# A change to a kernel

A Trainium2 kernel in raw Bass. Each change is traced through the code before it is run; then its result is given, and at the end why.

## The inputs

From the reference program:

~~~python
kernel_name = 'mk_early_fusion_d2_tok_img512_r4_8cd5a3'
~~~

The reference program's inputs, by name, type and shape:

~~~text
x: float32 [16, 112, 112, 3]
txt: float32 [16, 77, 128]
L0_tok_conv_w: float32 [16, 16, 15, 128]
L0_tok_conv_b: float32 [128]
L0_tok_gamma: float32 [128]
L0_tok_beta: float32 [128]
L0_tok_dense_w: float32 [128, 128]
L0_tok_dense_b: float32 [128]
L0_attn_in_proj_w: float32 [384, 128]
L0_attn_in_proj_b: float32 [384]
L0_attn_out_proj_w: float32 [128, 128]
L0_attn_out_proj_b: float32 [128]
L0_attn_t: float32 [8]
L0_ffn_Wr: float32 [128, 4]
L0_ffn_br: float32 [4]
L0_ffn_Wgate: float32 [4, 128, 4]
L0_ffn_bgate: float32 [4, 4]
L0_ffn_W1: float32 [16, 128, 512]
L0_ffn_W3: float32 [16, 128, 512]
L0_ffn_W2: float32 [16, 512, 128]
L1_attn_Wx0: float32 [128, 1280]
L1_attn_Wh0: float32 [256, 1280]
L1_attn_b0: float32 [1280]
L1_attn_Wx1: float32 [256, 1280]
L1_attn_Wh1: float32 [256, 1280]
L1_attn_b1: float32 [1280]
L1_attn_Wfc: float32 [256, 128]
L1_attn_bfc: float32 [128]
L1_ffn_W1: float32 [8, 128, 256]
L1_ffn_b1: float32 [8, 256]
L1_ffn_W2: float32 [8, 256, 128]
L1_ffn_b2: float32 [8, 128]
L1_ffn_Wg: float32 [128, 8]
L1_ffn_bg: float32 [8]
~~~

## The kernel

This version passes the check below. Parts that the changes do not touch are left out, as marked.

~~~python
import math
from contextlib import ExitStack
import concourse.bass as bass
from concourse import mybir
F32 = mybir.dt.float32
F32R = mybir.dt.float32r
BF16 = mybir.dt.bfloat16
F16 = mybir.dt.float16
I32 = mybir.dt.int32
ALU = mybir.AluOpType
ACT = mybir.ActivationFunctionType
AX = mybir.AxisListType.X
P = 128
BATCH, SIDE, COLORS = 16, 112, 3
PATCH = 16
GRID = SIDE // PATCH
WIDE = PATCH + 2
WORDS = 77
PATCHES = GRID * GRID
SEQ = PATCHES + WORDS
TOKENS = SEQ * BATCH
NBLK = 4
BLK = TOKENS // NBLK
TILES = TOKENS // SEQ
D = 128
ROWS2 = 2 * WIDE * COLORS
RCH = WIDE // 2
EMB = PATCHES * BATCH
EBLK = EMB // 2
SHIFTS = 5
HEADS, HD = 8, 16
HALF = HEADS // 2
PAD = P // HALF
E0, GROUPS, H0 = 16, 4, 512
C0 = H0 // P
W0 = 3 * H0
E1, H1 = 8, 256
C1 = H1 // P
F0 = 2 * H1
RH = 256
KH = RH // P
GCH = 5 * RH // P
GP = GCH * P
GW = GCH * BATCH
# ... lines 45 to 50 stand in the diff
W_SCALE = 64.0
ROUND = 4
LAG = 3
HID_SCALE = 4.0
PICKS = 4
PAIRS = PICKS * TOKENS
NT = (PAIRS + E0 * (P - 1)) // P
COMBOS = PICKS * TILES
XW2 = 2 * D
XG, LOOK = 7, 5
YR = 4
DOWN_LAG = 3
WHOLE = float(3 << 22)
NT1 = (TOKENS + E1 * (P - 1)) // P
XR = XW2 // 2 + 8
F_ROW = 2 * F0
X1_LOADS = (0, 1, 3, 7, 12, 17, NT1)
CONV_B, GAMMA, BETA, DENSE_B, OUT_B, FC_B, QKV_B = 0, 1, 2, 3, 4, 5, 6
FB1 = QKV_B + 6
NCOLS = FB1 + E1 * C1
C_ID, C_DIST, C_SEL = 0, P, P + SEQ
C_PRI = C_SEL + GW
NCONST = C_PRI + E1
K_ID, K_BEFORE, K_ALL, K_COUNT = 0, P, P + SEQ, P + 2 * SEQ
NCONST16 = K_COUNT + P
N_TOK, N_DUMP, N_KROW, N_COUNT, N_AHEAD = 0, TILES, TILES + NT, TILES + NT + PICKS * NT, TILES + NT + PICKS * NT + P
NNUM = N_AHEAD + SEQ
def build(nc, taps_in, patches_in, txt_in, cols_in, const_in, dense_in, qkvw_in, outw_in, heads_in, w0_in,
          route_in, routeb_in, rec_in, recb_in, fcw_in, f_in, fb2_in, fg_in, fgb_in, out):
    x_dram = nc.dram_tensor("x_scratch", (TOKENS, XW2), F16, kind="Internal").ap()
    y_dram = nc.dram_tensor("y_scratch", (PAIRS + NT * P, D), F32, kind="Internal").ap()
    xs_dram = nc.dram_tensor("x1_scratch", (NT1 * P, XR), F32, kind="Internal").ap()
    y1_dram = nc.dram_tensor("y1_scratch", (TOKENS + NT1 * P, D), F32, kind="Internal").ap()
    with ExitStack() as ctx:
        SBUF_AT, SBUF_END = 16512, 229344
        top = [SBUF_AT]
        def sb(name, shape, dt=F32, at=None):
            here = top[0] if at is None else at
            size = math.prod(shape[1:]) * (2 if dt == F16 else 4)
            if at is None:
                top[0] = here + (size + 31) // 32 * 32
            assert here + size <= SBUF_END, name
            return nc.alloc_sbuf_tensor_at(name, shape, dt, offset=here)
        sems = {}
        def sg(name):
            if name not in sems:
                sems[name] = ctx.enter_context(nc.semaphore(name))
            return sems[name]
        def reach(eng, name, value):
            if not isinstance(value, int) or value > 0:
                eng.wait_ge(sg(name), value)
        def settle(eng):
            eng.wait_ge(sg("filled"), 5)
        low_banks = [ctx.enter_context(nc.psum_tensor(f"bank{i}", [P, 512], F32)) for i in range(4)]
        quad = ctx.enter_context(nc.psum_tensor("quad", [P, 4, 512], F32))
        bank = [b[:, :] for b in low_banks] + [quad[:, i, :] for i in range(4)]
        stream = sb("stream", [P, TOKENS])
        xn = sb("xn", [P, TOKENS])
        mean_mat = sb("mean_mat", [P, P])
        cols = sb("cols", [P, NCOLS])
        const = sb("const", [P, NCONST])
        eps = sb("eps", [P, 3])
        half_mean = sb("half_mean", [P, 2, 32])
        spread_row = sb("spread_row", [P, 2, P])
        warm = sb("warm", [P, 1])
        one = sb("one", [P, 1])
        ident = const[:, C_ID:C_ID + P]
        const16 = sb("const16", [P, NCONST16], F16)
        numbers = sb("numbers", [P, NNUM])
        W0_AT = top[0]
        w0s = sb("w0s", [P, E0 * 2 * W0], F16)
        POST = E0 * W0
        post = sb("post", [P, POST], F32, at=W0_AT)
        AREA_AT = top[0]
        AREA = (SBUF_END - AREA_AT) // 32 * 8
        area = sb("area", [P, AREA])
        def region(start, end=AREA, over=area):
            at = [start]
            def view(words, parts=P):
                a = over[0:parts, at[0]:at[0] + words]
                at[0] += words
                assert at[0] <= end, (at[0], end)
                return a
            return view, at
        view, at = region(0)
        sq = view(NBLK * BLK).rearrange("p (u n) -> p u n", u=NBLK)
        STAGE = at[0]
# ... lines 138 to 142 left out
        LOADED = AREA - (6 * P + 2 * P + 4 * HEADS)
        assert at[0] <= LOADED
        view, at = region(LOADED)
# ... lines 146 to 148 left out
        view, at = region(STAGE + 2 * W0, LOADED)
# ... lines 150 to 160 left out
        view, at = region(STAGE)
        REC_AT = at[0]
        rec_w = view(7 * 2 * GP // 2).bitcast(F16).rearrange("p (w s n) -> p w s n", w=7, s=2)
        X16_AT = at[0]
# ... lines 165 to 186 left out
        PAIR_AT = at[0]
        late_raw = area[:, REC_AT:REC_AT + 4 * W0].rearrange("p (u n) -> p u n", u=4)
        view, at = region(REC_AT + 4 * W0, X16_AT)
        tile_hot = view(COMBOS * NT // 2, SEQ).bitcast(F16).rearrange("p (c n) -> p c n", c=COMBOS)
        view, at = region(PAIR_AT)
# ... lines 192 to 194 left out
        view, at = region(PAIR_AT)
# ... lines 196 to 205 left out
        view, at = region(0, POST, post)
        hist = view(KH * TOKENS).rearrange("p (t n) -> p t n", t=SEQ)
        xcur = view(2 * PAIR * 2 * BATCH // 2).bitcast(F16).rearrange("p (q n) -> p q n", q=2)
        xcur_parts = xcur.rearrange("p q (t g b) -> p q t g b", t=PAIR, g=2)
        hpair0 = view(2 * KH * PAIR * 2 * BATCH // 2).bitcast(F16).rearrange(
            "p (q k s g b) -> p q k s g b", q=2, k=KH, s=PAIR, g=2)
        hpair1 = view(2 * KH * 2 * BATCH // 2).bitcast(F16).rearrange("p (u k g b) -> p u k g b", u=2, k=KH, g=2)
        pre = view(2 * GW).rearrange("p (l n) -> p l n", l=2)
        gates = view(2 * 7 * SW).rearrange("p (l n) -> p l n", l=2)
        prod = view(2 * 2 * SW).rearrange("p (l n) -> p l n", l=2)
        tanh_c = view(2 * SW).rearrange("p (l n) -> p l n", l=2)
        out_h = view(2 * SW).rearrange("p (l n) -> p l n", l=2)
        hfull = view(2 * 4 * SW).rearrange("p (l u n) -> p l u n", l=2, u=4)
        bias_cast = view(2 * 3 * P // 2).bitcast(BF16).rearrange("p (l s n) -> p l s n", l=2, s=3)
        bias_part = view(2 * P // 2).bitcast(BF16).rearrange("p (l n) -> p l n", l=2)
        bias_sel = view(PAIR * GW // 2).bitcast(BF16)
        fc_w = view(KH * D).rearrange("p (k n) -> p k n", k=KH)
        fg_w = view(E1)
        fg_b = view(E1, SEQ)
        Y_AT = at[0]
        view, at = region(Y_AT, POST, post)
        y_all = view(COMBOS * D, SEQ).rearrange("p (t k d) -> p t k d", k=PICKS, t=TILES)
        mixed = view(TILES * D, SEQ).rearrange("p (t d) -> p t d", t=TILES)
        view, at = region(X16_AT)
# ... lines 230 to 235 left out
        view, at = region(Y_AT, POST, post)
# ... lines 237 to 246 left out
        view, at = region(REC_AT)
# ... lines 248 to 262 left out
        assert at[0] <= X16_AT
        view, at = region(0, POST, post)
# ... lines 265 to 284 left out
        def norm_pe(pe, tag, src, banks, wait, between=lambda: None):
            n = len(src)
            for j in range(n):
                wait(pe, j)
                pe.matmul(banks[j][:, 0:src[j].shape[1]], mean_mat[:, :], src[j], start=True, stop=True
                          ).then_inc(sg("mean"), 1)
            pe.wait_ge(sg("spread_row"), SPREAD_ROWS)
            for j in range(n):
                variance_of(pe, tag, j, src[j].shape[1] // 2, banks[n])
            between()
            pe.wait_ge(sg("inverted"), STAGES[tag] + AGAIN[tag])
            for j in range(n):
                scale_of(pe, j, src[j].shape[1] // 2, banks[j])
# ... lines 298 to 303 left out
        def scale_of(pe, j, width, out):
            part = slice(32 * j, 32 * j + 32)
            for h in range(2):
                ins = pe.matmul(out[:, h * width:(h + 1) * width], spread_row[part, h, :],
                                sq[part, 0, 0:width], start=True, stop=True)
# ... lines 309 to 321 left out
        def norm_dve(dve, tag, src, dst, banks, between=lambda: None, ahead=lambda: None):
            n = len(dst)
            for j in range(n):
                dve.wait_ge(sg("mean"), NORM[tag] + j + 1)
                dve.tensor_tensor(dst[j], src[j], banks[j][:, 0:src[j].shape[1]], ALU.subtract
# ... lines 327 to 332 left out
            for j in range(n):
                dve.wait_ge(sg("scale_ps"), NORM[tag] + AGAIN[tag] + j + 1)
                dve.tensor_tensor(dst[j], dst[j], banks[j][:, 0:src[j].shape[1]], ALU.mult).then_inc(sg("normed"), 1)
# ... lines 336 to 340 left out
        EARLY = 6
        W_FETCHES = [len(range(u, E0, EARLY)) for u in range(EARLY)]
        NUMBERS = 5 + PICKS
        def number(at, n, parts=P):
            return numbers[0:parts, at:at + n]
        def w_raw(e):
            if e >= 2 * EARLY:
                return late_raw[:, e - 2 * EARLY, :]
            at = E0 - EARLY + e % EARLY
            return w0s[:, at * 2 * W0:(at + 1) * 2 * W0].bitcast(F32)
# ... lines 351 to 360 left out
        def w_high(act, e):
# ... lines 362 to 364 left out
            act.activation(w_half(e, 0), w_raw(e), ACT.Copy, scale=W_SCALE).then_inc(sg("w_high"), 1)
            if e in LOW_POOL:
                act.activation(w_raw(e), w_raw(e), ACT.Copy, scale=W_SCALE).then_inc(sg("w_scaled"), 1)
# ... lines 368 to 388 left out
        def tok_pool(pool):
# ... lines 390 to 399 left out
            def count(at, n, step, base, per_row):
                pool.iota(numbers[:, at:at + n], [[step, n]], base=base, channel_multiplier=per_row,
                          allow_small_or_imprecise_dtypes=True).then_inc(sg("numbers"), 1)
            count(N_TOK, TILES, SEQ, 1, 1)
            count(N_DUMP, NT, P, PAIRS + 1, 1)
# ... lines 405 to 407 left out
            count(N_COUNT, P, 1, 0, 0)
            count(N_AHEAD, SEQ, 1, 0, -1)
# ... lines 410 to 488 left out
        def here(m, first, last):
            return not isinstance(m, int) or first <= m <= last
        def at_image(t, b):
            return t[:, :, b] if isinstance(b, int) else t[:, :, bass.ds(b, 1)].rearrange("p t b -> p (t b)")
# ... lines 493 to 503 left out
        def att_pool(pool):
            normed(pool, "ln1")
            def gather(m, u):
                if here(m, 2, BATCH):
# ... lines 508 to 511 left out
            def step(m, u):
                if here(m, 0, BATCH - 2):
                    gather(m + 1, u + 1)
                if here(m, 1, BATCH):
# ... lines 516 to 519 left out
                if here(m, 2, BATCH + 1):
# ... lines 521 to 525 left out
        def att_pe(pe):
# ... lines 527 to 531 left out
            def step(m, u):
                project, weigh = here(m, 0, BATCH - 1), here(m, 3, BATCH + 2)
                w = (u - 3) % ROUND
                if here(m, 1, BATCH):
                    pe.wait_ge(sg("qk"), m)
                    pe.wait_ge(sg("vb"), m)
                    if here(m, 2, BATCH):
# ... lines 539 to 549 left out
                if weigh:
                    pe.wait_ge(sg("soft0"), m - 2)
                    pe.wait_ge(sg("soft1"), m - 2)
                    for a in range(2):
                        if here(m, 4, BATCH + 2):
# ... lines 555 to 564 left out
                if weigh:
                    if here(m, 4, BATCH + 2):
# ... lines 567 to 582 left out
        def att_act(act):
# ... lines 584 to 587 left out
            def step(m, u):
                if here(m, 2, BATCH + 1):
# ... lines 590 to 593 left out
                if here(m, 3, BATCH + 2):
                    for a in range(2):
                        act.wait_ge(sg(f"turned_ps{a}"), m - 2)
                        if here(m, 4, BATCH + 2):
# ... lines 598 to 600 left out
                if here(m, 0, BATCH - 1):
                    act.wait_ge(sg("qk_ps"), m + 1)
                    if here(m, 2, BATCH):
# ... lines 604 to 608 left out
                if here(m, 3, BATCH + 2):
# ... lines 610 to 618 left out
        def att_dve(dve):
            norm_dve(dve, "ln1", [st_blocks[j] for j in WORDS_FIRST], [xn_blocks[j] for j in WORDS_FIRST], bank)
            dve.wait_ge(sg("decay"), 1)
            def step(m, u):
                if here(m, 4, BATCH + 2):
                    dve.wait_ge(sg("heads_ps"), m - 3)
                if here(m, 1, BATCH):
                    v = (u - 1) % ROUND
                    dve.wait_ge(sg("scores"), m)
                    if here(m, 0, BATCH - 1):
# ... lines 629 to 635 left out
                if here(m, 0, BATCH - 1):
                    dve.wait_ge(sg("values"), m + 1)
                    dve.tensor_copy(vb[:, u, :], quad[0:SEQ, 0, 2 * SEQ:2 * SEQ + 2 * P]).then_inc(sg("vb"), 1)
                if here(m, 2, BATCH + 1):
# ... lines 640 to 756 left out
        def ffn_pe(pe):
# ... lines 758 to 795 left out
            def expert_of(i):
                return nc.values_load(expert_at[0:1, i:i + 1], engines=(mybir.EngineType.PE,), min_val=0,
                                      max_val=(E0 - 1) * 2 * W0,
                                      skip_runtime_bounds_check_because="expert_f is the minimum with the last expert")
# ... lines 800 to 850 left out
            def centre_pe(j, ready, part=slice(0, BLK)):
                pe.wait_ge(sg("routed"), ready)
                return pe.matmul(LN3_BANK[j][:, part], centre, st_blocks[j][:, part], start=True, stop=True)
# ... lines 854 to 883 left out
        def ffn_act(act):
# ... lines 885 to 887 left out
            for j in range(NBLK):
                act.wait_ge(sg("rows_ps"), j + 1)
                act.activation(x16[:, j * QUARTER:(j + 1) * QUARTER, 0, :],
                               bank[ROWS_BANK[j]][0:SEQ, :].rearrange("p (t d) -> p t d", t=QUARTER), ACT.Copy,
                               scale=H_SCALE).then_inc(sg("x16_high"), 1)
# ... lines 893 to 908 left out
            for i in range(NT + 1):
                if i + PE_AHEAD < NT:
                    turned(i + PE_AHEAD)
                if i < NT:
# ... lines 913 to 915 left out
                    act.activation(silu[:, i % 2, :], gate_bank(i), ACT.Silu, scale=1.0 / (H_SCALE * W_SCALE)
# ... lines 917 to 919 left out
                if late_tile(i) is not None:
                    w_high(act, late_tile(i))
                w = rec_tile(i)
                if w is not None:
# ... lines 924 to 926 left out
                    for part, scale in REC_PARTS:
                        ins = act.activation(rec_w[:, w, 0, part], rec_raw[:, part], ACT.Copy, scale=scale)
# ... lines 929 to 935 left out
            for t in range(TILES):
# ... lines 937 to 939 left out
                act.activation(mixed[:, t, :], y_all[:, t, 0, :], ACT.Copy, scale=share[:, t:t + 1]
# ... lines 941 to 946 left out
            act.activation(sq[:, 0, 0:HALF_BLK], LN3_ROWS[:, 0:HALF_BLK], ACT.Sqrt, bias=eps[:, 2:3],
                           scale=1.0 / H_SCALE ** 2).then_inc(sg("deviation"), 1)
# ... lines 949 to 1075 left out
        def ffn_dve(dve):
# ... lines 1077 to 1088 left out
            for i in range(NT + DOWN_LAG):
# ... lines 1090 to 1101 left out
                if late_tile(i - 1) is not None:
                    w_low_dve(dve, late_tile(i - 1))
                w = rec_tile(i - 1)
                if w is not None:
                    dve.wait_ge(sg("rec_high"), w + 1)
                    for part, scale in REC_PARTS:
                        ins = dve.scalar_tensor_tensor(out=rec_w[:, w, 1, part], in0=rec_raw[:, part], scalar=scale,
                                                       in1=rec_w[:, w, 0, part], op0=ALU.mult, op1=ALU.subtract)
# ... lines 1110 to 1133 left out
        def biases(dve):
# ... lines 1135 to 1142 left out
            for step in range(PAIR):
                for part, scale in ((slice(0, 2 * KH), H_SCALE * W_SCALE / 2), (slice(2 * KH, GCH), H_SCALE * W_SCALE)):
                    ins = dve.tensor_scalar(
                        bias_sel[0:96, :].rearrange("p (m s b) -> p m s b", m=GCH, s=PAIR)[:, part, step, :],
                        const[0:96, C_SEL:C_SEL + GW].rearrange("p (m b) -> p m b", m=GCH)[:, part],
                        scale, None, ALU.mult)
                ins.then_inc(sg("bias"), 1)
        BEHIND = 2 * PAIR
# ... lines 1151 to 1155 left out
        FC_PARTS = [(j, slice(0, BLK)) for j in range(NBLK - 1)]
        FC_OUT = [bank[b] for b in (*FC_BANK, 6)]
        FC_PARTS += [(NBLK - 1, slice(0, SPLIT * BATCH - (NBLK - 1) * BLK)),
                     (NBLK - 1, slice(SPLIT * BATCH - (NBLK - 1) * BLK, BLK))]
        CAND, CELL, OUT, MEM = 2 * SW, 3 * SW, 4 * SW, 5 * SW
        xn_steps = xn[:, :].rearrange("p (t b) -> p t b", b=BATCH)
        hist_k = hist.rearrange("p t n -> p (t n)").rearrange("p (k t b) -> p k t b", k=KH, b=BATCH)
        def pair_banks(l, q):
            return bank[4 * l + 2 * q], bank[4 * l + 2 * q + 1]
        def wave(eng, both):
            for t in range(2 * BEHIND):
                both(t, t % 4)
            with eng.Fori(2, SEQ // 4) as i:
                for u in range(4):
                    both(i * 4 + u, u)
            for t in range(SEQ // 4 * 4, SEQ + BEHIND + 1):
                both(t, t % 4)
        def rec_sp(sp):
            sp.wait_ge(sg("routed"), NBLK + 1)
            sp.dma_start(fc_w, fcw_in).then_inc(sg("fcw_in"), 16)
            sp.dma_start(b2_row, fb2_in.rearrange("(z e) d -> z e d", z=1)).then_inc(sg("fg_in"), 16)
            sp.dma_start(fg_w, fg_in).then_inc(sg("fg_in"), 16)
            sp.dma_start(fg_b, fgb_in.broadcast_to([SEQ, E1])).then_inc(sg("fg_in"), 16)
            for u in range(2):
                half = slice(u * E1 // 2, (u + 1) * E1 // 2)
                sp.dma_start(f_raw[:, half, :], f_in[half].rearrange("e p n -> p e n")).then_inc(sg("f_in"), 16)
        def rec_pool(pool):
            normed(pool, "ln3", 1)
            def load(t, q):
                if here(t, 2 * PAIR, SEQ):
                    pool.wait_ge(sg("pre_y0"), t - 3)
                if isinstance(t, int) and t in (FIRST.stop, FIRST.stop + PAIR):
                    normed(pool, "ln3", 2 if t == FIRST.stop else NBLK + 1)
                settle(pool)
                rows = xn_steps[:, bass.ds(t, PAIR)]
                pool.tensor_copy(xcur_parts[:, q, :, 0, :], rows).then_inc(sg("xcur_high"), PAIR)
                pool.wait_ge(sg("xcur_high"), t + PAIR)
                settle(pool)
                pool.tensor_tensor(xcur_parts[:, q, :, 1, :], rows, xcur_parts[:, q, :, 0, :], ALU.subtract
                                   ).then_inc(sg("xcur"), PAIR)
            load(0, 0)
            def both(t, u):
                if u % PAIR == 0 and here(t, 0, SEQ - 4):
                    load(t + PAIR, 1 - u // PAIR)
                if here(t, BEHIND + 1, SEQ + BEHIND):
                    v = (u - 1) % 4
                    pool.wait_ge(sg("state1"), t - BEHIND)
                    settle(pool)
                    pool.tensor_copy(hist_k[:, :, bass.ds(t - BEHIND - 1, 1), :].rearrange("p k t b -> p k (t b)"),
                                     hfull[:, 1, v, :].rearrange("p (k b) -> p k b", k=KH)
                                     ).then_inc(sg("hist"), 1)
            for t in range(2 * BEHIND):
                both(t, t % 4)
            with pool.Fori(2, SEQ // 4) as i:
                for u in range(4):
                    both(i * 4 + u, u)
            for t in range(SEQ // 4 * 4, SEQ + BEHIND + 1):
                both(t, t % 4)
        LOW_FIRST, LOW_AHEAD = 1, 7
        def f_high(act, e):
            act.activation(fw[:, e * F_ROW:e * F_ROW + F0], f_raw[:, e, :], ACT.Copy, scale=W_SCALE
                           ).then_inc(sg("f_high"), 1)
        def connected(act, n):
            j, part = FC_PARTS[n]
            act.wait_ge(sg("fc"), n + 1)
            if n >= 2:
                act.wait_ge(sg("recurred"), min(n, NBLK - 1) - 1)
            act.activation(fc_sb[:, j % 2, part], FC_OUT[n][:, part], ACT.Identity, bias=col(FC_B),
                           scale=1.0 / H_SCALE).then_inc(sg("fc_sb"), 1)
        def add_connected(dve, n):
            j, part = FC_PARTS[n]
            dve.wait_ge(sg("fc_sb"), n + 1)
            dve.tensor_tensor(st_blocks[j][:, part], st_blocks[j][:, part], fc_sb[:, j % 2, part], ALU.add
                              ).then_inc(sg("recurred"), 1)
        def centre1_pe(pe, j):
            pe.wait_ge(sg("centre1"), 1)
            pe.wait_ge(sg("recurred"), j + 1 if j < NBLK - 1 else len(FC_PARTS))
            pe.matmul(LN4_BANKS[j][:, 0:BLK], centre1, st_blocks[j], start=True, stop=True).then_inc(sg("mean"), 1)
        def rec_pe(pe):
            pe.wait_ge(sg("bias"), PAIR + 1)
# ... lines 1236 to 1242 stand in the diff
                for m in which:
                    mm = pe.matmul(chunk_at(l, q, m, first, operand.shape[1]), rec_w[:, w, 0, m * P:(m + 1) * P], operand,
                                   start=False, stop=False, skip_group_check=True)
                return mm
            def low_weights(l, q, w, operand, first, which):
                for m in which:
                    mm = pe.matmul(chunk_at(l, q, m, first, operand.shape[1])[:, :, 0, :],
                                   rec_w[:, w, 1, m * P:(m + 1) * P], operand[:, :, 0, :],
                                   start=False, stop=False, skip_group_check=True)
                return mm
            def chunks(l, q, w, operand, which):
# ... lines 1254 to 1264 stand in the diff
            def own(l, n, u, states):
                q, odd, w = u // PAIR, u % PAIR, (WH0, WH1)[l]
                pe.wait_ge(sg(f"high{l}"), n)
# ... lines 1268 to 1276 stand in the diff
                    mm = high_weights(l, q, w + k, states[k], odd, OM)
                mm.then_inc(sg(f"pre_y{l}"), 1)
            def connect(n, k):
                j, part = FC_PARTS[n]
# ... lines 1281 to 1287 stand in the diff
                               start=(k == 0), stop=(k == KH - 1))
                if k == KH - 1:
# ... lines 1290 to 1303 stand in the diff
                        pe.wait_ge(sg("xcur"), t + 2 * PAIR)
                    chunks(0, 1 - q, WX0, xcur_parts[:, 1 - q], OM if odd else IFC)
# ... lines 1306 to 1313 stand in the diff
                            normed(pe, "ln3", t + 1)
                        start_bias(1, 1 - q)
                        if isinstance(t, int) and t == SEQ:
                            pe.wait_ge(sg("state0"), t)
# ... lines 1318 to 1327 stand in the diff
            centre1_pe(pe, 0)
            for k in range(KH):
                connect(NBLK, k)
        UNSCALE = 1.0 / (H_SCALE * W_SCALE)
# ... lines 1332 to 1356 stand in the diff
                    act.activation(b2[:, :, 0, :], b2_row, ACT.Copy, scale=HID_SCALE * W_SCALE
                                   ).then_inc(sg("f_high"), 1)
                if isinstance(t, int) and t == SEQ + 1:
                    act.wait_ge(sg("f_in"), 32)
                    f_high(act, 0)
                if isinstance(t, int) and t in (SEQ + 2, SEQ + 3):
                    connected(act, t - SEQ - 2)
            wave(act, both)
            connected(act, 2)
            act.activation(warm[:, :], warm[:, :], ACT.Sqrt)
            connected(act, 3)
            connected(act, 4)
        def rec_dve(dve):
            def apply(n):
                j, cols_of = (0, FIRST_COLS) if n == 0 else (0, REST_COLS) if n == 1 else (n - 1, slice(0, BLK))
                dve.wait_ge(sg("centred"), LN3 + j + 1)
                dve.wait_ge(sg("scale_ps"), LN3 + n + 1)
                dve.tensor_tensor(xn_blocks[j][:, cols_of], xn_blocks[j][:, cols_of], LN3_BANK[j][:, cols_of], ALU.mult
                                  ).then_inc(sg("normed"), 1)
            for l in range(2):
                dve.memset(gates[:, l, CELL:CELL + SW], 0.0).then_inc(sg("cell_zero"), 1)
            dve.wait_ge(sg("cell_zero"), 2)
            dve.wait_ge(sg("deviation"), STAGES["ln3"])
            dve.reciprocal(sq[:, 0, FIRST_COLS], sq[:, 0, FIRST_COLS]).then_inc(sg("inverted"), 1)
            apply(0)
            rest = slice(FIRST.stop * BATCH, HALF_BLK)
# ... lines 1383 to 1394 stand in the diff
                                         in1=gates[:, l, CAND:CAND + 2 * SW], op0=ALU.add, op1=ALU.mult
                                         ).then_inc(sg(f"part{l}"), 1)
            def new_cell(l, n):
                dve.wait_ge(sg(f"part{l}"), n * 3 - 2)
                dve.scalar_tensor_tensor(out=gates[:, l, CELL:CELL + SW], in0=prod[:, l, SW:2 * SW], scalar=0.5,
                                         in1=prod[:, l, 0:SW], op0=ALU.mult, op1=ALU.add
                                         ).then_inc(sg(f"cell{l}"), 1)
            def pair_of(l, u):
                return hpair1[:, u % 2] if l else hpair0[:, u // PAIR, :, u % PAIR]
            def new_state(l, n, u):
                if l == 1 and isinstance(n, int) and n > SEQ - 6:
                    dve.wait_ge(sg("hist"), n - 4)
                dve.wait_ge(sg(f"tanh_c{l}"), 2 * n - 1)
                dve.scalar_tensor_tensor(out=out_h[:, l], in0=gates[:, l, OUT:OUT + SW], scalar=H_SCALE,
                                         in1=tanh_c[:, l], op0=ALU.mult, op1=ALU.mult).then_inc(sg(f"part{l}"), 1)
            def store_state(l, n, u):
                dve.wait_ge(sg(f"part{l}"), n * 3 - 1)
                dve.wait_ge(sg(f"tanh_c{l}"), 2 * n)
                high = pair_of(l, u)[:, :, 0, :]
                full = hfull[:, l, u, :].rearrange("p (k b) -> p k b", k=KH)
                mem = gates[:, l, MEM:MEM + SW].rearrange("p (k b) -> p k b", k=KH)
                scaled = out_h[:, l].rearrange("p (k b) -> p k b", k=KH)
                dve.scalar_tensor_tensor(out=high, in0=mem, scalar=H_SCALE, in1=scaled, op0=ALU.mult, op1=ALU.add
                                         ).then_inc(sg(f"high{l}"), 1)
                dve.scalar_tensor_tensor(out=full, in0=mem, scalar=H_SCALE, in1=scaled, op0=ALU.mult, op1=ALU.add
                                         ).then_inc(sg(f"part{l}"), 1)
            def store_low(l, n, u):
                dve.wait_ge(sg(f"part{l}"), n * 3)
                dve.tensor_tensor(pair_of(l, u)[:, :, 1, :], hfull[:, l, u, :].rearrange("p (k b) -> p k b", k=KH),
                                  pair_of(l, u)[:, :, 0, :], ALU.subtract).then_inc(sg(f"state{l}"), 1)
            def both(t, u):
                first_layer, second_layer = here(t, 0, SEQ - 1), here(t, BEHIND, SEQ + BEHIND - 1)
                n0, n1 = t + 1, t - BEHIND + 1
# ... lines 1428 to 1460 stand in the diff
        ROWS1_BANK = (5, 6, 2, 3)
        PREFIX1, EXPERT1 = bank[4], bank[0]
        EW1 = TILES * E1
        T1_banks = [bank[b].bitcast(F16)[:, 0:XW2] for b in (0, 1)]
        up1_banks = [bank[b][:, 0:H1] for b in (2, 3)]
        y1_banks = [bank[b][:, 0:2 * D].rearrange("p (s d) -> p s d", s=2) for b in (4, 5)]
        OUT1_BANK = (6, 7, 0, 1)
        TURN_AHEAD1, DOWN_LAG1 = 2, 2
        x1_load = [next(g for g in range(len(X1_LOADS) - 1) if i < X1_LOADS[g + 1]) for i in range(NT1)]
        def last_sp(sp):
            sp.wait_ge(sg("numbers"), NUMBERS + 2)
            rows = xs_dram.rearrange("(u p) n -> p u n", p=P)
            sp.dma_start(rows[:, :, 0:ID], blank.rearrange("p (u n) -> p u n", u=1).broadcast_to([P, PADS, ID])
                         ).then_inc(sg("xs_clear"), 16)
            sp.dma_start(rows[:, :, ID:XR].bitcast(I32), pad_ids).then_inc(sg("xs_clear"), 16)
            sp.wait_ge(sg("x1_out"), 16 * TILES)
            for g in range(len(X1_LOADS) - 1):
                i, n = X1_LOADS[g], X1_LOADS[g + 1] - X1_LOADS[g]
                sp.dma_start(xs[:, i:i + n, :], xs_dram[i * P:(i + n) * P, :].rearrange("(u p) n -> p u n", p=P)
                             ).then_inc(sg(f"fetched{g}"), 16)
            sp.wait_ge(sg("y1_out"), 16 * NT1)
            for j in range(NBLK):
                sp.dma_start(y1[:, j * QUARTER:(j + 1) * QUARTER, :],
                             y1_dram[j * BLK:(j + 1) * BLK, :].rearrange("(p t) d -> p t d", p=SEQ)
                             ).then_inc(sg(f"y1_in{j}"), 16)
            for j in range(NBLK):
                sp.wait_ge(sg("final"), j + 1)
                sp.dma_start(blk(out, j), st_blocks[j]).then_inc(sg("out"), 16)
            sp.wait_ge(sg("out"), NBLK * 16)
        def last_pool(pool):
            pool.wait_ge(sg("centred"), NORM["ln4"] + NBLK)
            pool.memset(blank, 0.0).then_inc(sg("numbers"), 1)
            pool.iota(pad_ids, [[P, PADS], [0, XR - ID]], base=TOKENS, channel_multiplier=1
                      ).then_inc(sg("numbers"), 1)
            pool.iota(xrow[:, :, ID:XR].bitcast(I32), [[SEQ, TILES], [0, XR - ID]], base=0, channel_multiplier=1
                      ).then_inc(sg("numbers"), 1)
            pool.memset(ones, 1.0).then_inc(sg("numbers"), 1)
            pool.wait_ge(sg("xs_clear"), 32)
            pool.wait_ge(sg("numbers"), NUMBERS + 4)
            pool.wait_ge(sg("route_dve"), AFTER["slot"])
            for t in range(TILES):
                if t % QUARTER == 0:
                    pool.wait_ge(sg("x16_low"), NBLK + t // QUARTER + 1)
                pool.indirect_dma_start(xs_dram, bass.IndirectOffsetOnAxis(slot[:, t:t + 1].bitcast(mybir.dt.uint32), 0),
                                        xrow[:, t, :], None).then_inc(sg("x1_out"), 16)
                if t == TILES // 2 - 1:
                    pool.memset(warm[:, :], 0.0).then_inc(sg("numbers"), 1)
            for i in range(NT1):
                pool.wait_ge(sg("y_sb"), NT + i + 1)
                pool.indirect_dma_start(y1_dram, bass.IndirectOffsetOnAxis(
                    xs[:, i, ID:ID + 1].bitcast(mybir.dt.uint32), 0), y1_sb[:, i, :], None).then_inc(sg("y1_out"), 16)
        KEPT = 44
        def keep_clock(pe, out, n):
            for _ in range(n):
                pe.matmul(out[:, 0:4 * P], ident16, ident16.rearrange("p (z n) -> p z n", z=1).broadcast_to([P, 4, P]),
                          start=True, stop=True, skip_group_check=True)
        def last_pe(pe):
            for j in range(1, NBLK):
                centre1_pe(pe, j)
            for j in range(NBLK):
                variance_of(pe, "ln4", j, HALF_BLK, LN4_BANKS[NBLK])
            keep_clock(pe, bank[6], 8)
            pe.wait_ge(sg("inverted"), STAGES["ln4"] + AGAIN["ln4"])
            for j in range(NBLK):
                pe.wait_ge(sg("centred"), NORM["ln4"] + j + 1)
                scale_of(pe, j, HALF_BLK, LN4_BANKS[j])
            pe.wait_ge(sg("fg_in"), 48)
            for t in range(TILES):
                normed(pe, "ln4", t * NBLK // TILES + 1)
                mm = pe.matmul(bank[7][0:SEQ, t * E1:(t + 1) * E1], xn[:, t * SEQ:(t + 1) * SEQ], fg_w,
                               start=True, stop=True)
                if t % 2 == 1 and t < TILES - 2:
                    keep_clock(pe, bank[6], 1)
            mm.then_inc(sg("f_logits"), 1)
            def rows_of(j):
                for t in range(j * QUARTER, (j + 1) * QUARTER):
                    mm = pe.transpose(bank[ROWS1_BANK[j]][0:SEQ, t % QUARTER * D:(t % QUARTER + 1) * D],
                                      xn[:, t * SEQ:(t + 1) * SEQ], ident)
                mm.then_inc(sg("rows_ps"), 1)
            rows_of(0)
# ... lines 1541 to 1562 left out
            def expert_of(i):
                return nc.values_load(expert1_at[0:1, 0, i:i + 1], engines=(mybir.EngineType.PE,), min_val=0,
                                      max_val=(E1 - 1) * F_ROW,
                                      skip_runtime_bounds_check_because="expert1_f is the minimum with the last expert")
# ... lines 1567 to 1627 left out
        def last_act(act):
# ... lines 1629 to 1644 left out
            for j in range(NBLK):
                act.wait_ge(sg("rows_ps"), NBLK + j + 1)
                act.activation(xrow16[:, j * QUARTER:(j + 1) * QUARTER, 0:D],
                               bank[ROWS1_BANK[j]][0:SEQ, :].rearrange("p (t d) -> p t d", t=QUARTER), ACT.Copy,
                               scale=H_SCALE).then_inc(sg("x16_high"), 1)
# ... lines 1650 to 1654 left out
            def bias_of(i):
                return nc.values_load(expert1_at[0:1, 1, i:i + 1], engines=(mybir.EngineType.Activation,), min_val=0,
                                      max_val=(E1 - 1) * C1,
                                      skip_runtime_bounds_check_because="expert1_f is the minimum with the last expert")
# ... lines 1659 to 1662 left out
            for i in range(NT1):
# ... lines 1664 to 1669 left out
                for c in range(C1):
                    ins = act.activation(hid1[:, i % 2, c * P:(c + 1) * P], up1_banks[i % 2][:, c * P:(c + 1) * P], ACT.Relu,
                                         bias=f_bias[:, bass.ds(r + c, 1)], scale=HID_SCALE / (H_SCALE * W_SCALE))
# ... lines 1673 to 1796 left out
def kernel(**inputs):
# ... lines 1798 to 1829 left out
    for s in range(3):
        for m in range(GCH):
# ... lines 1832 to 1839 left out
    for s in range(3):
        for l in range(2):
            recb[32 * s:32 * s + GCH, l] = a[f"L1_attn_b{l}"].reshape(GCH, P)
    f2 = a["L1_ffn_W2"].reshape(E1, C1, P, D).transpose(0, 2, 1, 3).reshape(E1, P, H1)
    f = np.concatenate([a["L1_ffn_W1"], f2], axis=2)
    arrays = {
# ... lines 1846 to 1849 left out
        "fcw": a["L1_attn_Wfc"].reshape(KH, P, D).transpose(1, 0, 2), "f": f, "fb2": a["L1_ffn_b2"],
# ... lines 1851 to 1861 left out
~~~

## The check

Each version is built for the chip and then run in the instruction-level simulator with its race detector on. The run must end, and the outputs must be finite and agree with the reference within bounds. A version can fail by a data race, a semaphore race, a deadlock, NaN or inf, wrong values, a read of memory that it has not written, or a refusal by the build. The simulator fills memory that was never written with NaN and refuses most reads of bytes that still belong to an earlier tile.

## Change 1, to the kernel above

~~~diff
--- before.py
+++ after.py
@@ -45,6 +45,7 @@
 SW = KH * BATCH
 PAIR = 2
 XCH = 3 * KH
+BCH = XCH // 2
 XW = XCH * BATCH
 WX0, WH0, WX1, WH1 = 0, 1, 3, 5
 H_SCALE = 1024.0
@@ -1236,7 +1237,7 @@
             pe.wait_ge(sg("rec_low"), 7)
             def chunk_at(l, q, m, first, steps):
                 x, y = pair_banks(l, q)
-                to, at = (x, m * 64) if m < XCH else (y, (m - XCH) * 64)
+                to, at = (x, m * 64) if m < BCH else (y, (m - BCH) * 64)
                 return to[:, at + first * 32:at + (first + steps) * 32].rearrange(
                     "p (s g b) -> p s g b", s=steps, g=2)
             def high_weights(l, q, w, operand, first, which):
@@ -1254,11 +1255,12 @@
                 low_weights(l, q, w, operand, 0, which)
                 return high_weights(l, q, w, operand, 0, which)
             IFC, OM, TOP = range(XCH), range(XCH, GCH), range(1)
+            LATER, SOONER = range(BCH), range(BCH, XCH)
             def from_first(q, k, which):
                 return chunks(1, 1 - q, WX1 + k, hpair0[:, 1 - q, k], which)
             def start_bias(l, q):
                 x, y = pair_banks(l, q)
-                for to, lo, n in ((x, 0, XCH), (y, XCH, GCH - XCH)):
+                for to, lo, n in ((x, 0, BCH), (y, BCH, GCH - BCH)):
                     pe.matmul(to[:, 0:n * 64].rearrange("p (a g b) -> p a g b", g=2, b=BATCH)[:, :, 0, :],
                               bias_part[0:96, l, :], bias_sel[0:96, lo * 32:(lo + n) * 32].rearrange(
                                   "p (a b) -> p a b", b=BATCH), start=True, stop=False, skip_group_check=True)
@@ -1268,9 +1270,13 @@
                 for k in range(KH):
                     low_weights(l, q, w + k, states[k], odd, IFC)
                 pe.wait_ge(sg(f"state{l}"), n)
-                for k in range(KH):
-                    mm = high_weights(l, q, w + k, states[k], odd, IFC)
-                mm.then_inc(sg(f"pre_x{l}"), 1)
+                for part in (SOONER, LATER):
+                    for k in range(KH):
+                        mm = high_weights(l, q, w + k, states[k], odd, part)
+                    mm.then_inc(sg(f"pre_x{l}"), 1)
+            def own_rest(l, n, u, states):
+                q, odd, w = u // PAIR, u % PAIR, (WH0, WH1)[l]
+                pe.wait_ge(sg(f"sum_x{l}"), n * 2 + 1)
                 for k in range(KH):
                     low_weights(l, q, w + k, states[k], odd, OM)
                 for k in range(KH):
@@ -1281,7 +1287,7 @@
                 if k == 0:
                     pe.wait_ge(sg("fcw_in"), 16)
                     pe.wait_ge(sg("hist"), (j * BLK + part.stop + BATCH - 1) // BATCH)
-                    pe.wait_ge(sg("sum_x0"), SEQ - 2 if j < 2 else SEQ)
+                    pe.wait_ge(sg("sum_x0"), 2 * (SEQ - 2 if j < 2 else SEQ))
                     pe.wait_ge(sg("sum_y0"), SEQ - 2 if j < 2 else SEQ)
                 mm = pe.matmul(FC_OUT[n][:, part], fc_w[:, k, :],
                                blk(hist_k[:, k].rearrange("p t b -> p (t b)"), j)[:, part],
@@ -1290,14 +1296,18 @@
                     mm.then_inc(sg("fc"), 1)
             start_bias(0, 0)
             pe.wait_ge(sg("xcur"), PAIR)
-            chunks(0, 0, WX0, xcur_parts[:, 0], IFC).then_inc(sg("pre_x0"), 1)
+            chunks(0, 0, WX0, xcur_parts[:, 0], SOONER).then_inc(sg("pre_x0"), 1)
+            chunks(0, 0, WX0, xcur_parts[:, 0], LATER).then_inc(sg("pre_x0"), 1)
+            pe.wait_ge(sg("sum_x0"), 1)
             chunks(0, 0, WX0, xcur_parts[:, 0], OM).then_inc(sg("pre_y0"), 1)
             rest_of_scales(pe)
             def both(t, u):
                 q, odd = u // PAIR, u % PAIR
+                before = (u - 1) % 4
+                states0 = [hpair0[:, before // PAIR, k, before % PAIR:before % PAIR + 1] for k in range(KH)]
+                states1 = [hpair1[:, 1 - odd, k:k + 1] for k in range(KH)]
                 if here(t, 1, SEQ - 1):
-                    before = (u - 1) % 4
-                    own(0, t, u, [hpair0[:, before // PAIR, k, before % PAIR:before % PAIR + 1] for k in range(KH)])
+                    own(0, t, u, states0)
                 if here(t, 0, SEQ - 3):
                     if odd == 0:
                         start_bias(0, 1 - q)
@@ -1306,8 +1316,10 @@
                 if odd and here(t, PAIR, SEQ + 1):
                     from_first(q, 0, OM)
                     from_first(q, 1, TOP)
+                if here(t, 1, SEQ - 1):
+                    own_rest(0, t, u, states0)
                 if here(t, BEHIND + 1, SEQ + BEHIND - 1):
-                    own(1, t - BEHIND, u, [hpair1[:, 1 - odd, k:k + 1] for k in range(KH)])
+                    own(1, t - BEHIND, u, states1)
                 if here(t, PAIR, SEQ + 1):
                     if odd == 0:
                         if isinstance(t, int) and t in (PAIR, 2 * PAIR):
@@ -1318,10 +1330,14 @@
                     if odd == 0:
                         from_first(q, 0, IFC)
                     else:
-                        for which, name in ((IFC[1:], "pre_x1"), (OM, "pre_y1")):
+                        for which, name in ((SOONER, "pre_x1"), (LATER[1:], "pre_x1"), (OM, "pre_y1")):
+                            if which is OM and isinstance(t, int) and t == PAIR + 1:
+                                pe.wait_ge(sg("sum_x1"), 1)
                             mm = from_first(q, 1, which)
                             if isinstance(t, int) and t == PAIR + 1:
                                 mm.then_inc(sg(name), 1)
+                if here(t, BEHIND + 1, SEQ + BEHIND - 1):
+                    own_rest(1, t - BEHIND, u, states1)
                 for j, k in FC_AFTER.get(t, ()) if isinstance(t, int) else ():
                     connect(j, k)
             wave(pe, both)
@@ -1332,25 +1348,26 @@
         def rec_act(act):
             act.activation(warm[:, :], warm[:, :], ACT.Sigmoid)
             def gates_x(l, n):
-                act.wait_ge(sg(f"sum_x{l}"), n)
+                act.wait_ge(sg(f"sum_x{l}"), n * 2)
                 act.activation(gates[:, l, 0:3 * SW], pre[:, l, 0:3 * SW], ACT.Tanh, scale=UNSCALE
                                ).then_inc(sg(f"gates{l}"), 1)
             def gate_out(l, n):
                 act.wait_ge(sg(f"sum_y{l}"), n)
-                act.activation(gates[:, l, OUT:OUT + SW], pre[:, l, 3 * SW:4 * SW], ACT.Sigmoid, scale=UNSCALE)
+                act.activation(gates[:, l, OUT:OUT + SW], pre[:, l, 3 * SW:4 * SW], ACT.Sigmoid, scale=UNSCALE
+                               ).then_inc(sg(f"tanh_c{l}"), 1)
             def memory(l, n):
                 act.activation(gates[:, l, MEM:MEM + SW], pre[:, l, 4 * SW:5 * SW], ACT.Tanh, scale=UNSCALE
                                ).then_inc(sg(f"tanh_c{l}"), 1)
             def cell_of(l, n):
                 act.wait_ge(sg(f"cell{l}"), n)
-                act.activation(tanh_c[:, l], gates[:, l, CELL:CELL + SW], ACT.Tanh, scale=0.5).then_inc(sg(f"tanh_c{l}"), 1)
+                act.activation(tanh_c[:, l], gates[:, l, CELL:CELL + SW], ACT.Tanh, scale=0.5)
             def both(t, u):
                 for l, n, there in ((0, t + 1, here(t, 0, SEQ - 1)),
                                     (1, t - BEHIND + 1, here(t, BEHIND, SEQ + BEHIND - 1))):
                     if there:
                         gates_x(l, n)
+                        cell_of(l, n)
                         gate_out(l, n)
-                        cell_of(l, n)
                         memory(l, n)
                 if isinstance(t, int) and t == SEQ:
                     act.wait_ge(sg("fg_in"), 48)
@@ -1383,12 +1400,15 @@
             dve.reciprocal(sq[:, 0, rest], sq[:, 0, rest]).then_inc(sg("inverted"), 1)
             def sum_part(l, n, u, name):
                 x, y = pair_banks(l, u // PAIR)
-                src, first, count = (x, 0, XCH) if name == "x" else (y, XCH, GCH - XCH)
-                dve.wait_ge(sg(f"pre_{name}{l}"), n)
+                src, first, count = {"x": (x, 0, BCH), "a": (y, BCH, XCH - BCH), "y": (y[:, (XCH - BCH) * 64:], XCH, GCH - XCH)}[name]
+                if name == "y":
+                    dve.wait_ge(sg(f"pre_y{l}"), n)
+                else:
+                    dve.wait_ge(sg(f"pre_x{l}"), n * 2 - 1 if name == "a" else n * 2)
                 dve.tensor_reduce(pre[:, l, first * BATCH:(first + count) * BATCH].rearrange("p (m b) -> p m b", b=BATCH),
                                   src[:, 0:count * 64].rearrange(
                                       "p (m s g b) -> p s m b g", m=count, s=PAIR, g=2)[:, u % PAIR], AX, ALU.add
-                                  ).then_inc(sg(f"sum_{name}{l}"), 1)
+                                  ).then_inc(sg(f"sum_y{l}" if name == "y" else f"sum_x{l}"), 1)
             def products(l, n):
                 dve.wait_ge(sg(f"gates{l}"), n)
                 dve.scalar_tensor_tensor(out=prod[:, l], in0=gates[:, l, 0:2 * SW], scalar=1.0,
@@ -1428,33 +1448,37 @@
                 ending = here(t, BEHIND + 1, SEQ + BEHIND)
                 v = (u - 1) % 4
                 if first_layer:
+                    sum_part(0, n0, u, "a")
                     sum_part(0, n0, u, "x")
                 if ending:
                     new_state(1, n1 - 1, v)
                     store_state(1, n1 - 1, v)
+                if first_layer:
+                    products(0, n0)
+                if ending:
                     store_low(1, n1 - 1, v)
-                if first_layer:
-                    sum_part(0, n0, u, "y")
                 if isinstance(t, int) and t == SEQ + 2:
                     dve.tensor_tensor(centre1, ident, mean_mat[:, :], ALU.subtract).then_inc(sg("centre1"), 1)
                 if isinstance(t, int) and t in (SEQ + 3, SEQ + 4):
                     add_connected(dve, t - SEQ - 3)
                 if first_layer:
-                    products(0, n0)
                     new_cell(0, n0)
+                    sum_part(0, n0, u, "y")
                 if second_layer:
+                    sum_part(1, n1, u, "a")
                     sum_part(1, n1, u, "x")
                 if first_layer:
                     new_state(0, n0, u)
                     store_state(0, n0, u)
+                if second_layer:
+                    products(1, n1)
+                if first_layer:
                     store_low(0, n0, u)
-                if second_layer:
-                    sum_part(1, n1, u, "y")
                 if isinstance(t, int) and t < NBLK:
                     apply(t + 1)
                 if second_layer:
-                    products(1, n1)
                     new_cell(1, n1)
+                    sum_part(1, n1, u, "y")
             wave(dve, both)
             for n in range(2, len(FC_PARTS)):
                 add_connected(dve, n)
~~~

### Trace

1. Hunks in order.
- Constants: adds `BCH = XCH // 2`.
- `chunk_at`: moves the x/y bank split from chunk 6 to chunk 3.
- `IFC`/`OM` line: adds `LATER` and `SOONER`. `start_bias` uses the new split.
- `own`: gives two increments of `pre_x{l}`. New `own_rest` waits on `sum_x{l}` and holds the OM matmuls.
- `connect`: doubles its `sum_x0` wait.
- PE start and PE `both`: split `pre_x0`, place `own_rest` for both layers, add `sum_x1` and `sum_x0` waits.
- ACT: doubled `sum_x` wait, `cell_of` before `gate_out`, and the `tanh_c` increment moves to `gate_out`.
- DVE `sum_part`: a third part "a". DVE `both`: reordered.

2. Sizes. `KH = 2`, `BATCH = 16`, `SW = 32`, `GCH = 10`, `XCH = 6`, `BCH = 3`, `PAIR = 2`, `BEHIND = 2 * PAIR = 4`, `SEQ = 49 + 77 = 126`. IFC is 0..5, OM is 6..9, LATER is 0..2 and SOONER is 3..5. Bank x holds chunks 0..2 in 192 columns. Bank y holds 3..9 in 448 fp32 columns, within the 512 of one bank. Chunk 6 starts at column 192, and `y[:, (XCH - BCH) * 64:]` also starts at 192, so part "y" reads columns 192..447.

3. Does `start_bias` still cover every chunk? For y, `lo = 3, n = 7`. The output view has 14 groups of 16. `bias_sel[0:96, 96:320]` is 224 wide, also 14 groups of 16. Both banks get one `start=True`, and the g=1 columns find their bits clear and are overwritten by the first later write. The Trainium skill's PSUM page says exactly that of `first_mm`, which clears the whole bank's bits. Values are the same sums as before.

4. Is bank y read by DVE while PE writes OM into it? The Trainium skill's PSUM page makes any two engines on one bank and quadrant at once a collision. For layer 0 step t, `own` increments `pre_x0` to 2t+1 after SOONER and to 2t+2 after LATER. DVE "a" for n = t+1 waits `n * 2 - 1` = 2t+1 and "x" waits 2t+2. LATER writes only bank x, so "a" on bank y may overlap it. `own_rest` waits `sum_x0 >= 2t+1`, which is "a" of that step done. Between `own` and `own_rest`, PE writes pair 1-q of layer 0 and pair 1-q of layer 1, not this pair. The layer-0 reads are separated.

5. Is the next step's write to the same pair held off the "y" read? `own(0, t)` opens with `pe.wait_ge(sg(f"high{l}"), n)`. `high0` comes from `store_state`, behind `new_state`, which waits `tanh_c >= 2n - 1`. That value is given by `gate_out`, which waits `sum_y >= n`. So the last "y" read precedes the next write, and `start_bias(0, 1 - q)` at even t stands after `own(0, t)` as well.

6. `cell_of` now has no increment, so is `tanh_c` data ready for `new_state`? `gate_out` follows `cell_of` on the ACT queue, which the PSUM page calls strict FIFO, and its increment fires on completion. `new_state` reads both results after 2n-1. `memory` then gives 2n, which `store_state` waits for. Counts match at two per step.

7. Layer-0 liveness for t = 0..3. PE start: SOONER gives `pre_x0` = 1, LATER gives 2, then `pe.wait_ge(sg("sum_x0"), 1)`. DVE both(0) runs "a" at `pre_x0 >= 1`, so that wait ends. DVE then does "x", products (after `gates_x` at `sum_x0 >= 2`), `new_cell`, and "y" after `pre_y0 >= 1`. PE t=1: `own(0,1)` brings `pre_x0` to 4; t=2 brings 6; t=3 brings 8. Each `own_rest(0, t)` waits for 2t+1, which DVE both(t) supplies as its first instruction. Pool's `load` waits `pre_y0 >= t - 3` on an earlier step, so it does not hold PE. No cycle so far.

8. Layer-1 start, with the new line
`if which is OM and isinstance(t, int) and t == PAIR + 1: pe.wait_ge(sg("sum_x1"), 1)`.
It runs on PE in both(3), u = 3, q = 1, odd = 1, inside `here(t, PAIR, SEQ + 1)`. The unrolled head of `wave` is `range(8)`, so t is an int, and `which` is the OM object itself. PE has just incremented `pre_x1` to 1 and 2. Who raises `sum_x1` to 1? Only `sum_part(1, n1, u, "a")` on DVE, under `second_layer = here(t, BEHIND, SEQ + BEHIND - 1)`, so first in DVE both(4).

9. Can DVE reach that instruction while PE stands in both(3)? DVE both(4) begins, since `first_layer` holds, with `sum_part(0, n0, u, "a")`, n0 = 5. It waits `pre_x0 >= 5 * 2 - 1 = 9`. By step 7 the value after PE both(3)'s `own(0, 3)` is 2 + 3·2 = 8. The ninth increment is SOONER of `own(0, 4)`, in PE both(4), which stands behind the `sum_x1` wait on the same PE stream.

10. Might another path break it? `sum_x1` has no other increment in the DVE body, and `pre_x0` comes only from the start lines and `own`. DVE instructions are in program order, with four more first-layer items ("x", products, `new_cell`, "y") ahead of the layer-1 "a". The "y" item for n0 = 5 also needs PE both(4). So PE waits on DVE both(4) and DVE both(4) waits on PE both(4). ACT and Pool only follow and supply neither semaphore.

11. Is the same shape present later? `own_rest(1, n)` at t waits `sum_x1 >= 2n + 1` with n = t - 4. DVE's layer-1 "a" in both(t) has n1 = n + 1 and needs `pre_x1 >= 2n + 1`, given by `own(1, n)` of the same PE t. Before it, DVE needs only layer-0 work of the same t, and `own_rest(0, t)` stands before `own(1)`. That pairing is level. The start is off by one trip: PE prefills layer 1's step 0 at t = 3 while DVE sums it at t = 4.

12. Remaining places. `connect` waits 2·(SEQ - 2) or 2·SEQ on `sum_x0`, matching two increments per step. `LATER[1:]` leaves chunk 0 to `TOP`, which is written earlier, so no chunk is lost. The banks of `LN3_BANK` and the body of `rest_of_scales` are left out; the diff does not alter them.

13. Ranking. The reads and writes traced up to t = 3 are ordered, so nothing printed fails before the cycle of steps 8 to 10, and that cycle is met on every schedule. The forecast is a deadlock: PE at t = 3 waiting `sum_x1 >= 1`, DVE at t = 4 waiting `pre_x0 >= 9`.

Verdict before the run: it deadlocks (chance of passing: 3 in 100).

### Result

The version deadlocked.

~~~text
DeadlockException: Deadlock detected!
simulate(): machine quiescent with 60 timeline(s) still parked — deadlock:
  core 0 I-1015: parked on SemWait { wait: SyncWait { sync_type: semaphore, id: 171, ant_name: Some("state1"), wait_mode: sem_ge_imm, wait_value: Some(1), wait_reg: None }, receive_overhead_ns: 8 }
  core 0 I-12783: parked on SemWait { wait: SyncWait { sync_type: semaphore, id: 211, ant_name: Some("sum_x0"), wait_mode: sem_ge_imm, wait_value: Some(10), wait_reg: None }, receive_overhead_ns: 8 }
  core 0 I-15111: parked on SemWait { wait: SyncWait { sync_type: semaphore, id: 210, ant_name: Some("pre_x0"), wait_mode: sem_ge_imm, wait_value: Some(9), wait_reg: None }, receive_overhead_ns: 7 }
[cut]
~~~

## Trying a fix

Steps 8 to 10 found it: `pre_x0` at 9 is DVE's layer-0 "a" in both(4), and `sum_x0` at 10 is ACT's `gates_x(0, 5)`. `state1` at 1 is Pool's history copy. The list is cut before PE's `sum_x1` wait.

~~~diff
--- before.py
+++ after.py
@@ -1331,7 +1331,5 @@
                         from_first(q, 0, IFC)
                     else:
-                        for which, name in ((SOONER, "pre_x1"), (LATER[1:], "pre_x1"), (OM, "pre_y1")):
-                            if which is OM and isinstance(t, int) and t == PAIR + 1:
-                                pe.wait_ge(sg("sum_x1"), 1)
+                        for which, name in ((OM, "pre_y1"), (SOONER, "pre_x1"), (LATER[1:], "pre_x1")):
                             mm = from_first(q, 1, which)
                             if isinstance(t, int) and t == PAIR + 1:
~~~

PE no longer waits at t = 3. OM is written before SOONER gives the first `pre_x1`, so layer 1's first "a" read of bank y follows both, and LATER touches only bank x. Counts and each chunk's summation order stay as they were. Later trips pair level by step 11, and each bank's reuse lies behind `high1`. The remaining risk is the tail, where `FC_BANK`, `LN4_BANKS` and `FC_AFTER` are left out. Chance of passing: 85 in 100.

The patched version passed the check.

The run confirms that the cycle is gone and that no left-out tail line trips the check; the patched version was not run on a chip. The patch cures the fault. It gives up the place of SOONER and LATER ahead of OM in the prefill, on every odd trip that runs that loop.

The printed part of the message does not show PE's `sum_x1` wait, nor where in the cut list it would stand; that wait follows from the code. "PE no longer waits at t = 3" is too wide: the waits in `own(0, 3)` and `own_rest(0, 3)` remain. "each bank's reuse lies behind `high1`" is false for layer 0, whose banks rest on `high0`.

## Why change 1 failed

The rule, from the code, is that a wait must not need an increment that lies behind it in a cycle of program orders. Before the change, the layer-1 start had no wait between its matmul groups: all of IFC lay in bank x and OM in bank y, so DVE's first read could not meet the OM writes. A chip would hang too: the Trainium skill's page on hangs names unsatisfiable semaphore waits (chip not run).

The trace in hindsight. The forecast was right, and steps 8 and 9 decided it. Step 10 is false in "`sum_x1` has no other increment in the DVE body": layer 1's "x" part raises `sum_x1` as well, but it stands behind the "a" part in the same trip, so it cannot break the cycle.

Step 11 is false in "DVE needs only layer-0 work of the same t": under `ending`, DVE also runs `new_state(1, n1 - 1, v)` and `store_state(1, n1 - 1, v)` ahead of layer 1's "a". Their waits look to earlier layer-1 steps, so its conclusion holds; the patched version keeps that order and ends.

The pass also leaves no checker objection to the moved `tanh_c` increment of step 6 or to the bank split of steps 2 to 5. Step 12 rightly left `LN3_BANK` and `rest_of_scales` open.

To carry over. When a new wait is added to a software-pipelined start, find the trip in which the other engine first issues the increment, and count whether that engine can get there with what the waiting engine has already given.
